# A change to a kernel

A Trainium2 kernel in raw Bass. Each change is traced through the code before it is run; then its result is given, and at the end why.

## The inputs

From the reference program:

~~~python
kernel_name = 'mk_recurrent_d1_jaxref_r8_c19768'
_drawn_inputs = setup_inputs
def setup_inputs(seed: int=0):
    np.random.seed(seed)
    _w = jnp.asarray
    def _L0_attn_setup():
        import jax, jax.numpy as jnp
        import numpy as np
        B, S, E, H = (2, 256, 256, 16)
        NOPE, ROPE, VD = (128, 64, 128)
        QH = NOPE + ROPE
        LORA = 64
        ROPE_THETA = 10000.0
        EPS = 1e-06
        def _rope(xp, cos, sin):
            d2 = xp.shape[-1] // 2
            x1, x2 = (xp[..., :d2], xp[..., d2:])
            return jnp.concatenate([x1 * cos - x2 * sin, x2 * cos + x1 * sin], axis=-1)
        key = jax.random.key(seed)
        ks = jax.random.split(key, 5)
        sd = lambda n: 1.0 / np.sqrt(n)
        return {'x': jax.random.normal(ks[0], (B, S, E), jnp.float32), 'wq': jax.random.normal(ks[1], (E, H * QH), jnp.float32) * sd(E), 'wkv_a': jax.random.normal(ks[2], (E, LORA + ROPE), jnp.float32) * sd(E), 'wkv_b': jax.random.normal(ks[3], (LORA, H * (NOPE + VD)), jnp.float32) * sd(LORA), 'wo': jax.random.normal(ks[4], (H * VD, E), jnp.float32) * sd(H * VD), 'kv_norm_scale': jnp.ones((LORA,), jnp.float32)}
    _L0_attn_in = _L0_attn_setup()
    def _L0_ffn_setup():
        import jax, jax.numpy as jnp
        import numpy as np
        HIDDEN = 256
        INTER = 704
        B, S = (2, 256)
        def _ternary(key, shape):
            return jax.random.randint(key, shape, -1, 2).astype(jnp.float32)
        key = jax.random.key(seed)
        ks = jax.random.split(key, 7)
        x = jax.random.normal(ks[0], (B, S, HIDDEN), dtype=jnp.float32)
        gate_w = _ternary(ks[1], (INTER, HIDDEN))
        up_w = _ternary(ks[2], (INTER, HIDDEN))
        down_w = _ternary(ks[3], (HIDDEN, INTER))
        gate_s = jax.random.uniform(ks[4], (INTER,), minval=0.01, maxval=0.1, dtype=jnp.float32)
        up_s = jax.random.uniform(ks[5], (INTER,), minval=0.01, maxval=0.1, dtype=jnp.float32)
        down_s = jax.random.uniform(ks[6], (HIDDEN,), minval=0.01, maxval=0.1, dtype=jnp.float32)
        return {'x': x, 'gate_w': gate_w, 'up_w': up_w, 'down_w': down_w, 'gate_s': gate_s, 'up_s': up_s, 'down_s': down_s}
    _L0_ffn_in = _L0_ffn_setup()
    _d = {'L0_attn_x': _L0_attn_in['x'], 'L0_attn_wq': _L0_attn_in['wq'], 'L0_attn_wkv_a': _L0_attn_in['wkv_a'], 'L0_attn_wkv_b': _L0_attn_in['wkv_b'], 'L0_attn_wo': _L0_attn_in['wo'], 'L0_attn_kv_norm_scale': _L0_attn_in['kv_norm_scale'], 'L0_ffn_gate_w': _L0_ffn_in['gate_w'], 'L0_ffn_up_w': _L0_ffn_in['up_w'], 'L0_ffn_down_w': _L0_ffn_in['down_w'], 'L0_ffn_gate_s': _L0_ffn_in['gate_s'], 'L0_ffn_up_s': _L0_ffn_in['up_s'], 'L0_ffn_down_s': _L0_ffn_in['down_s']}
    _x0 = _d['L0_attn_x']
    _d['L0_attn_x'] = jax.random.normal(jax.random.fold_in(jax.random.key(seed), 1), (1, 2048, 256), dtype=_x0.dtype)
    del _x0
    return _d
def setup_inputs(seed=0):
    import zlib
    import numpy as np
    out = dict(_drawn_inputs(seed))
    spreads = {'L0_attn_kv_norm_scale': (1.0, 0.6)}
    factors = {'L0_ffn_up_s': 2.809}
    for name, (base, spread) in spreads.items():
        noise = np.random.default_rng([zlib.crc32(name.encode()), seed]).standard_normal(out[name].shape)
        drawn = base * np.exp(spread * noise) if base else spread * noise
        out[name] = jnp.asarray(drawn.astype(out[name].dtype))
    for name, factor in factors.items():
        out[name] = (out[name] * factor).astype(out[name].dtype)
    return out
~~~

## The kernel

This version passes the check below. Parts that the changes do not touch are left out, as marked.

~~~python
from contextlib import ExitStack
import concourse.bass as bass
import concourse.mybir as mybir
F32 = mybir.dt.float32
F32R = mybir.dt.float32r
F16 = mybir.dt.float16
BF16 = mybir.dt.bfloat16
ALU = mybir.AluOpType
ACT = mybir.ActivationFunctionType
AX = mybir.AxisListType
P = 128
S, E = 2048, 256
H, NOPE, ROPE, VD, LORA = 16, 128, 64, 128, 64
# ... lines 14 to 17 left out
NT = S // P
KE = E // P
BANK = 512
BLK = BANK // P
NG = NT // BLK
PAIRS = H // 2
# ... lines 24 to 28 left out
HALF = NT // 2
PU = 2 * HALF
NU = PAIRS * PU
W0 = HALF * P
W12 = (HALF + 1) * P
TILE_ORDER = [t for k in range(HALF) for t in (NT - 1 - k, k)]
def tile_of(u, m):
    k = u % HALF
    return k if m == 2 else NT - 1 - k
def head_of(u):
    return u // HALF % 2
def width(u, m):
    k = u % HALF
    return (W0, (HALF - k) * P, (k + 1) * P)[m]
def first_key(m):
    return W0 if m == 1 else 0
def banks(u, m):
    n1 = -(-width(u, 1) // BANK)
    return (range(0, 2), range(2, 2 + n1), range(2 + n1, SBANKS))[m]
# ... lines 48 to 60 left out
    def after(self, kind, name):
        return self.counts[self.at[name]][kind]
# ... lines 63 to 66 left out
    def after(self, name):
        return self.index[name]
SETUP_ORDER = [("xT", 0, 0), ("xT", 0, 1), ("xT", 1, 0), ("xT", 1, 1), ("kv", 0), ("wqT", 0), ("xT", 2, 0), ("xT", 2, 1), ("kv", 1),
               ("wkvT", 0), ("xT", 3, 0), ("xT", 3, 1), ("pe3", 0), ("kv", 2), ("wabs", 0), ("kv", 3), ("K", 0, "B"), ("K", 0, "A"),
               ("pe0", 0), ("lat3", 0), ("K", 1, "B"), ("K", 1, "A"), ("lat0", 0), ("K", 2, "B"), ("K", 2, "A"),
               ("K", 3, "B"), ("K", 3, "A")]
WARM_UP = 44
SETUP_BANKS = 6
KIND = {"wqT": BY_ACT, "wkvT": BY_ACT, "wabs": SPLIT, "wvo": SPLIT, "xT": SPLIT, "K": SPLIT, "kv": BY_ACT}
KIND.update({f"pe{g}": BY_ACT for g in range(NG)})
KIND.update({f"lat{g}": SPLIT for g in range(NG)})
KIND.update({f"outT{q}": SPLIT for q in range(NG)})
KIND.update({f"outP{q}{h}": BY_DVE for q in range(NG) for h in "ab"})
FFN_UP = [("up", w, k, half) for w in range(2) for k in range(KE) for half in range(2)]
FFN_DOWN = [("down", i) for i in range(IT // 2)]
FFN_PREP = FFN_UP + FFN_DOWN
KIND.update({"up": SPLIT, "down": SPLIT})
JOBS_BEFORE = {0: ["outP0a", "outP0b"], 1: ["outT1"], 3: ["outP1a", "outP1b"], 4: ["outT2"], 6: ["outP2a", "outP2b"],
               7: ["outT3"], 9: ["outP3a"], 10: ["outP3b"]}
JOBS_OWN = {10: ["wvo"], 14: ["outT0"]}
# ... lines 87 to 95 stand in the diff
    if u in JOBS_FIRST:
        jobs += [(name, 0) for name in JOBS_FIRST[u]]
    if 0 <= u < NU:
        last = pair == PAIRS - 1
        if pair > 0:
            jobs += [(name, pair - 1) for name in JOBS_BEFORE.get(k, ())]
        jobs += [(name, pair) for name in (JOBS_OWN_LAST if last else JOBS_OWN).get(k, ())]
        if last:
            done = sum(n for i, n in FFN_COUNT.items() if i < k)
            jobs += FFN_PREP[done:done + FFN_COUNT.get(k, 0)]
        else:
            jobs += [(name, pair + 1) for name in JOBS_NEXT.get(k, ())]
    assert len(jobs) <= 2
    return jobs
# ... lines 110 to 113 left out
for u in range(-1, NU):
    for name in jobs_at(u):
        MAIN.add(name, KIND[name[0]])
MAIN_END = dict(MAIN.count)
for name in OUT_LAST:
# ... lines 119 to 121 left out
def after(kind, name):
    return slots_of(name).after(kind, name)
GROUP_ORDER = (3, 0, 2, 1)
def rope(g):
    return [f"rope{g}.{i}" for i in range(3)]
def side(h, g):
    return [f"{h}{g}hi", f"{h}{g}lo"]
POOL_KEY = [[f"rms{n}"] + [f"kr{n}.{i}" for i in range(6)] for n in range(NG)]
POOL_W = ["wpe_hi", "wpe_lo", "wkvs"]
POOL_SETUP = ["half", "ones", "ident0", "ident", "wkvs0", "wvT0", "v1", "identb", "mask0", "mask"] + [
    f"rstd{n}" for n in range(NG)] + [(w, 0) for w in POOL_W] + POOL_KEY[0] + POOL_KEY[1] + [(r, 0) for r in rope(3)] + POOL_KEY[2] + [
    (r, 0) for r in rope(0)] + POOL_KEY[3]
POOL_NEXT = {2: ["wpe_hi"], 3: ["wpe_lo"], 4: ["wkvs"], 7: rope(3)[:2], 8: [rope(3)[2], "A3hi"], 9: ["A3lo"], 10: rope(0)[:2],
             11: [rope(0)[2], "A0hi"], 12: ["A0lo", "B3hi"], 13: ["B3lo", rope(2)[0]], 14: rope(2)[1:], 15: side("A", 2) + ["B0hi"]}
POOL_OWN = {0: ["B0lo", rope(1)[0]], 1: rope(1)[1:], 2: side("A", 1), 3: side("B", 2), 4: side("B", 1)}
# ... lines 137 to 144 stand in the diff
    own = POOL_FIRST if pair == 0 else POOL_OWN_LAST if last else POOL_OWN
    steps = [(name, pair) for name in own.get(k, ())]
    if last:
        steps += POOL_FFN.get(k, [])
    else:
# ... lines 150 to 155 stand in the diff
def group_no(g, pair):
    return NG * pair + GROUP_ORDER.index(g)
def scores_through(u, m=2):
    return 3 * u + m + 1
def queries_free(head, g, pair):
    if pair == 0:
        return 0
    return scores_through((pair - 1) * PU + head * HALF + (HALF // 2 if g in (3, 0) else HALF) - 1)
def mla_gated_ffn_kernel(nc, x, wq, wkv_a, wkv_b, wo, kv_scale, gate_w, up_w, down_w, gate_s, up_s,
                         down_s, cos_in, sin_in, cosT_in, sinT_in, out):
    with ExitStack() as ctx:
        def sem(name):
            return ctx.enter_context(nc.semaphore(name))
        def sb(name, shape, dt=F32, where=ctx):
            return where.enter_context(nc.sbuf_tensor(name, shape, dt))
        xT_hi = sb("xT_hi", [P, KE, S], F32R)
        xT_lo = sb("xT_lo", [P, KE, S], F32R)
        acc = sb("acc", [P, NT, E])
        ident = sb("ident", [P, P])
# ... lines 175 to 182 stand in the diff
        wq_sb = ab("wq_sb", [P, KE, QW])
        wpe_hi = ab("wpe_hi", [P, KE, 2, ROPE], F32R)
        wpe_lo = ab("wpe_lo", [P, KE, 2, ROPE], F32R)
        wqT = ab("wqT", [P, 2, KE, P])
# ... lines 187 to 189 left out
        QA_hi, QA_lo = ab("QA_hi", [P, S], F32R), ab("QA_lo", [P, S], F32R)
        KA_hi, KA_lo = ab("KA_hi", [P, S], F32R), ab("KA_lo", [P, S], F32R)
        KB_hi, KB_lo = ab("KB_hi", [P, S], F32R), ab("KB_lo", [P, S], F32R)
        QB_hi, QB_lo = ab("QB_hi", [P, S], F32R), ab("QB_lo", [P, S], F32R)
# ... lines 194 to 215 left out
        ss = ub("ss", [P, NT])
        ms_eps = ub("ms_eps", [P, NT])
        rms = ub("rms", [P, NT])
        setup.close()
# ... lines 220 to 228 stand in the diff
        v = ab("v", [P, NT, VW + 1], F16)
        ones = ab("ones", [P, 1])
        wvT = ab("wvT", [P, 2, 2, P])
# ... lines 232 to 247 left out
        down_raw = fb("down_raw", [P, KE, IT * P])
# ... lines 249 to 254 left out
        silu_g = fb("silu_g", [P, 2, BANK])
        hid = fb("hid", [P, 2, BANK])
        hid_hi = fb("hid_hi", [P, 2, IT, BANK], F32R)
        x_in = fb("x_in", [P, NT, E])
        hid_lo = fb("hid_lo", [P, 2, IT, BANK], F32R)
        gate = fb("gate", [P, 2, 2, E])
        y = fb("y", [P, 2, 2, E])
        ffn.close()
        s_ps = ctx.enter_context(nc.psum_tensor("s_ps", [P, SBANKS, BANK], F32))
# ... lines 264 to 270 stand in the diff
        pool_done = sem("pool_done")
        dve_setup = sem("dve_setup")
        xn_done, kcat_done, wkva_done = sem("xn_done"), sem("kcat_done"), sem("wkva_done")
        var_ready, ms_ready = sem("var_ready"), sem("ms_ready")
        queries_split = sem("queries_split")
        swapped = sem("swapped")
# ... lines 277 to 283 stand in the diff
        hid_hi_done, hid_lo_done = sem("hid_hi_done"), sem("hid_lo_done")
        down_ready, gate_done = sem("down_ready"), sem("gate_done")
        gated, y_done = sem("gated"), sem("y_done")
        stored = [sem("stored0"), sem("stored1")]
        x_again = sem("x_again")
# ... lines 289 to 299 left out
            return s_ps[:, b[0]:b[-1] + 1, :].rearrange("p b c -> p (b c)")[:, 0:width(u, m)]
        def prob_of(u, m):
            w1 = width(u, 1)
# ... lines 303 to 316 stand in the diff
            return pool_done if m == 0 else lo_dve
        block = ctx.enter_context(nc.Block())
        @block.sync
        def _(sp):
            xv = x[0].rearrange("(t p) d -> p t d", p=P)
            for n in range(NG):
                sp.dma_start(acc[:, BLK * n:BLK * n + BLK, :], xv[:, BLK * n:BLK * n + BLK, :]).then_inc(x_loaded[n], 16)
            def load(pair):
                wqv = wq.rearrange("(k e) n -> e k n", k=KE)
                sp.dma_start(wq_sb[:], wqv[:, :, pair * QW:(pair + 1) * QW]).then_inc(wq_loaded, 16)
                sp.dma_start(wkv_sb[:], wkv_b[:, pair * KVW:(pair + 1) * KVW]).then_inc(wkv_loaded, 16)
            def load_wo(pair):
                wov = wo.rearrange("(h d) n -> d h n", d=VD)
                sp.dma_start(wo_sb[:], wov[:, pair * 2:pair * 2 + 2, :]).then_inc(wo_loaded, 16)
            def load_ffn():
                whole = INTER // P
                rest = INTER - whole * P
                sp.wait_ge(pool_done, POOL.after("down_zero"))
                for w, src in enumerate((gate_w, up_w)):
                    sp.dma_start(up_raw[:, w, 0:whole, :], src[0:whole * P, :].rearrange("(t p) e -> p t e", p=P)).then_inc(ffn_loaded, 16)
                    sp.dma_start(up_raw[0:rest, w, whole, :], src[whole * P:INTER, :]).then_inc(ffn_loaded, 16)
                for w, src in enumerate((gate_s, up_s)):
                    with nc.allow_non_contiguous_dma(reason="scales, one value to a partition"):
                        sp.dma_start(up_scale[:, w, 0:whole], src[0:whole * P].rearrange("(t p) -> p t", p=P)).then_inc(ffn_loaded, 16)
                        sp.dma_start(up_scale[0:rest, w, whole:whole + 1], src[whole * P:INTER].rearrange("(p o) -> p o", o=1)).then_inc(ffn_loaded, 16)
# ... lines 342 to 347 stand in the diff
                n = group_no(g, pair)
                if n >= 1:
                    before = GROUP_ORDER[(n - 1) % NG], (n - 1) // NG
                    sp.wait_ge(pool_done, POOL.after((f"rope{before[0]}.2", before[1])))
                for i in range(4):
                    a, b = slice(i * half, (i + 1) * half), slice((i ^ 1) * half, (i ^ 1) * half + half)
# ... lines 354 to 366 stand in the diff
                pair, k = divmod(u, PU)
                turn(u, 0)
                for name in jobs_at(u - 1):
                    if name[0].startswith("pe"):
# ... lines 371 to 376 stand in the diff
                    load(pair + 1)
# ... lines 378 to 384 stand in the diff
            yv = out[0].rearrange("(t p) d -> p t d", p=P)
            for u in range(2 * NG):
                sp.wait_ge(y_done, u + 1)
                sp.dma_start(yv[:, 2 * u:2 * u + 2, :], y[:, u % 2]).then_inc(stored[u % 2], 16)
            for done in stored:
                sp.wait_ge(done, 16 * NG)
        @block.tensor
        def _(pe_eng):
            def slot(name):
# ... lines 394 to 397 left out
                if i >= ring:
                    freed = "act" if order.kinds[i - ring] == BY_ACT else "dve"
                    pe_eng.wait_ge(act_freed if freed == "act" else dve_freed, order.counts[i - ring][freed])
                elif order is MAIN and i == 0:
                    pe_eng.wait_ge(act_freed, SETUP.count["act"])
                    pe_eng.wait_ge(dve_freed, SETUP.count["dve"])
# ... lines 404 to 414 left out
            def prep_job(name, pair):
                ps = slot((name, pair))
                if name == "wqT":
                    pe_eng.wait_ge(wq_loaded, 16 * (pair + 1))
# ... lines 419 to 422 left out
                elif name == "wkvT":
                    pe_eng.wait_ge(pool_done, POOL.after(("wkvs", pair)))
                    for i in range(4):
                        last = nc.tensor.transpose(ps[:, i * P:(i + 1) * P], wkvs[:, i * P:(i + 1) * P], ident[:])
                elif name == "wabs":
                    pe_eng.wait_ge(act_freed, after("act", ("wkvT", pair)))
# ... lines 429 to 432 left out
                elif name.startswith("lat"):
                    pe_eng.wait_ge(dve_freed, after("dve", ("wabs", pair)))
                    c = query_cols(int(name[3:]))
                    last = exact(ps, [(wabs_hi[:, k, :], wabs_lo[:, k, :], xT_hi[:, k, c], xT_lo[:, k, c]) for k in range(KE)])
                else:
                    g = int(name[2:])
                    pe_eng.wait_ge(pool_done, POOL.after(("wpe_lo", pair)))
                    if pair == 0:
                        pe_eng.wait_ge(dve_freed, after("dve", ("xT", g, KE - 1)))
                    c = query_cols(g)
# ... lines 443 to 445 left out
            def out_job(name, pair):
                ps = slot((name, pair))
                if name == "wvo":
                    pe_eng.wait_ge(wo_loaded, 16 * (pair + 1))
# ... lines 450 to 454 left out
                if name.startswith("outT"):
                    pe_eng.wait_ge(norm_done, pair * PU + HALF + 2 * q + 2)
                    for j in range(BLK):
                        last = nc.tensor.transpose(ps[:, j * P:(j + 1) * P], o_pair[:, TILE_ORDER[4 * q + j], :], ident[:])
                else:
                    pe_eng.wait_ge(dve_freed, after("dve", (f"outT{q}", pair)))
# ... lines 461 to 465 left out
            def ffn_job(name):
                ps = slot(name)
                if name in FFN_UP:
                    _, w, k, half = name
                    pe_eng.wait_ge(pool_done, POOL.after(f"up_scaled{w}"))
                    for j in range(IT // 2):
                        last = nc.tensor.transpose(ps[:, j * P:(j + 1) * P], up_raw[:, w, half * (IT // 2) + j, k * P:(k + 1) * P], ident[:])
                else:
                    pe_eng.wait_ge(pool_done, POOL.after("down_scaled"))
# ... lines 475 to 479 left out
            def job(name):
                if name in FFN_PREP:
                    ffn_job(name)
                elif name[0].startswith("out") or name[0] == "wvo":
                    out_job(*name)
                else:
                    prep_job(*name)
            def scores(u, m):
                pair, k = divmod(u, HALF)
                pair //= 2
                head, t, w, k0 = head_of(u), tile_of(u, m), width(u, m), first_key(m)
                if u >= 1:
                    pe_eng.wait_ge(exp_done, scores_through(u - 1, max(i for i in range(3) if set(banks(u - 1, i)) & set(banks(u, m)))))
                if k % (HALF // 2) == 0 and m != 1:
                    g = t // BLK
                    pe_eng.wait_ge(dve_freed, after("dve", (f"lat{g}", pair)))
                    if pair == 0 and head == 0 and g in GROUP_ORDER[:2]:
                        pe_eng.wait_ge(queries_split, GROUP_ORDER.index(g) + 1)
                    else:
                        pe_eng.wait_ge(pool_done, POOL.after((f"{'AB'[head]}{g}lo", pair)))
                q = slice(t * P, (t + 1) * P)
                for i, b in enumerate(banks(u, m)):
                    c0 = i * BANK
                    c = min(BANK, w - c0)
                    ends = c0 + c == w and m > 0
                    for j, (a, kk) in enumerate(((Q_hi, K_hi), (Q_hi, K_lo), (Q_lo, K_hi))):
                        mm = nc.tensor.matmul(s_ps[:, b, 0:c], a[head][:, q], kk[head][:, k0 + c0:k0 + c0 + c],
                                              start=(j == 0), stop=(j == 2 and not ends))
                    if ends:
# ... lines 509 to 515 stand in the diff
                pT = turned_of(u, m)
                c0 = (LORA + 1) * (m // 2)
                whole, part = o_ps[:, c0:c0 + LORA + 1], o_ps[:, c0:c0 + LORA]
                for b in range(n):
                    kb = first_key(m) // P + b
                    nc.tensor.matmul(whole, pT[:, b, :], v[:, kb, 0:LORA + 1], start=(m != 1 and b == 0), stop=False)
                    nc.tensor.matmul(part, pT[:, b, :], v[:, kb, LORA + 1:VW], start=False, stop=False)
                    last = nc.tensor.matmul(whole, pT[:, n + b, :], v[:, kb, 0:LORA + 1], start=False, stop=(m > 0 and b == n - 1))
                last.then_inc(pv_done, 1)
            def setup_job(name):
                ps = slot(name)
                n = name[1]
                if name[0] == "xT":
                    k = name[2]
                    pe_eng.wait_ge(xn_done, BLK * (n + 1))
                    for j in range(BLK):
                        last = nc.tensor.transpose(ps[:, j * P:(j + 1) * P], acc[:, BLK * n + j, k * P:(k + 1) * P], ident[:])
                elif name[0] == "kv":
                    pe_eng.wait_ge(wkva_done, 2)
                    pe_eng.wait_ge(dve_freed, after("dve", ("xT", n, KE - 1)))
                    for j in range(BLK):
                        last = exact(ps[:, j * P:(j + 1) * P], [(*a, wkva_hi[:, k, :], wkva_lo[:, k, :]) for k, a in enumerate(x_tile(BLK * n + j))])
                else:
                    c = 0 if name[2] == "B" else LORA
                    pe_eng.wait_ge(kcat_done, n + 1)
                    pe_eng.wait_ge(pool_done, POOL.after(f"kr{n}.5"))
# ... lines 542 to 544 left out
            pe_eng.wait_ge(pool_done, POOL.after("ident"))
# ... lines 546 to 552 left out
            pe_eng.wait_ge(dve_freed, SETUP.count["dve"])
            for u in range(-1, NU + 1):
                if u + 1 < NU:
                    scores(u + 1, 0)
# ... lines 557 to 569 stand in the diff
                    if j >= 2:
                        pe_eng.wait_ge(hid_done, j - 1)
                    if j == 0:
                        pe_eng.wait_ge(exp_done, 3 * NU)
                        pe_eng.wait_ge(dve_freed, after("dve", FFN_DOWN[-1]))
                    c = slice(n * BANK, (n + 1) * BANK)
# ... lines 576 to 580 left out
                    if j < len(OUT_LAST):
                        out_job(*OUT_LAST[j])
            def down(n):
                pe_eng.wait_ge(hid_lo_done, IT * (n + 1))
                if n == 0:
                    pe_eng.wait_ge(norm_done, NU)
                for tp in range(2):
                    u = 2 * n + tp
                    if u >= 2:
                        pe_eng.wait_ge(gate_done, u - 1)
# ... lines 591 to 597 left out
            for n in range(1, NG):
                gate_up(n)
                down(n - 1)
            down(NG - 1)
        @block.scalar
        def _(act):
# ... lines 604 to 608 left out
            def prep_job(name, pair):
                ps = slot_of((name, pair))
                if name == "wqT":
                    copy(wqT[:].rearrange("p h k e -> p (h k e)"), ps).then_inc(act_freed, 1)
                elif name == "wkvT":
# ... lines 614 to 616 left out
                    copy(wvT[:, pair % 2, 1, LORA:P], blocks[:, 1, 1, 0:LORA]).then_inc(act_freed, 1)
                elif name == "wabs":
                    copy(wabs_hi[:].rearrange("p k c -> p (k c)"), ps[:, 0:KE * P]).then_inc(hi_done, 1)
                elif name.startswith("lat"):
                    g = int(name[3:])
                    c = query_cols(g)
# ... lines 623 to 626 left out
                else:
                    n = group_no(int(name[2:]), pair)
                    if n >= 1:
                        before = GROUP_ORDER[(n - 1) % NG], (n - 1) // NG
                        act.wait_ge(swapped, 64 * n)
                        act.wait_ge(pool_done, POOL.after((f"rope{before[0]}.0", before[1])))
                    copy(q_pe[:], ps).then_inc(act_freed, 1)
            def out_job(name, pair):
                if name == "wvo":
                    copy(wvo_hi[:], slot_of((name, pair))[:, 0:E]).then_inc(hi_done, 1)
                elif name.startswith("outT"):
                    copy(oT_hi[:], slot_of((name, pair))).then_inc(hi_done, 1)
            def ffn_job(name):
# ... lines 640 to 646 stand in the diff
                    c = IT // 2 * P
                    copy(upT_hi[:, w, k, half * c:(half + 1) * c], ps[:, 0:c]).then_inc(hi_done, 1)
                else:
                    i = name[1]
                    copy(downT_hi[:, 2 * i:2 * i + 2, :].rearrange("p t e -> p (t e)"), ps).then_inc(hi_done, 1)
            def job(name):
                if name in FFN_PREP:
                    ffn_job(name)
                elif name[0].startswith("out") or name[0] == "wvo":
                    out_job(*name)
                else:
                    prep_job(*name)
            def exponentials(u, m):
                act.wait_ge(max_ready, 2 * u + 1 + m // 2)
                if u >= 1:
                    act.wait_ge(lo_sem(m), lo_count(u - 1, 2 if m == 1 and u % HALF == 0 else m))
                r = (2 * u + m // 2) % 4
# ... lines 664 to 682 stand in the diff
                    copy(xT_hi[:, k, n * BANK:(n + 1) * BANK], slot_of(name)).then_inc(hi_done, 1)
                elif name[0] == "kv":
                    n = name[1]
                    copy(kraw[:, BLK * n:BLK * n + BLK, :].rearrange("p t c -> p (t c)"), slot_of(name)).then_inc(act_freed, 1)
                elif name[0] == "K":
                    _, n, which = name
                    copy(K_hi["AB".index(which)][:, n * BANK:(n + 1) * BANK], slot_of(name)).then_inc(hi_done, 1)
                else:
                    prep_job(*name)
            for u in range(NU + 1):
                if u < NU:
# ... lines 694 to 704 stand in the diff
                act.wait_ge(hid_done, j + 1)
                if n >= 2:
                    act.wait_ge(down_ready, 2 * (n - 1))
                copy(hid_hi[:, n % 2, it, :], hid[:, j % 2, :]).then_inc(hid_hi_done, 1)
# ... lines 709 to 714 left out
            for j in range(NG * IT):
# ... lines 716 to 719 left out
                if j < len(OUT_LAST):
                    out_job(*OUT_LAST[j])
# ... lines 722 to 726 left out
            hidden_hi(NG * IT - 1)
            for u in range(2 * NG - 4, 2 * NG):
                out_gate(u)
        @block.vector
        def _(dve):
# ... lines 732 to 736 left out
            def lo_of(name, dst, hi, cols=slice(0, BANK)):
# ... lines 738 to 741 left out
            def lat_lo(name):
                c = query_cols(int(name[0][3:]))
# ... lines 744 to 747 left out
            def out_job(name, pair):
                if name == "wvo":
# ... lines 750 to 761 left out
            def ffn_job(name):
                if name in FFN_UP:
# ... lines 764 to 769 left out
            def job(name):
                if name in FFN_PREP:
                    ffn_job(name)
                elif name[0].startswith("out") or name[0] == "wvo":
                    out_job(*name)
                elif name[0] == "wabs":
                    wabs_lo_of(name)
                elif name[0].startswith("lat"):
                    lat_lo(name)
            def row_max(u, m):
                src = score_bank(u, m)
                r = (2 * u + m // 2) % 4
                dve.wait_ge(scores_ready, scores_through(u, m))
# ... lines 783 to 789 left out
            def prob_low(u, m):
                w = width(u, m)
                both = halves_of(u, m)
                dve.wait_ge(prob_hi, scores_through(u, m))
                nc.vector.tensor_tensor(both[:, w:2 * w], prob_of(u, m), both[:, 0:w], ALU.subtract).then_inc(lo_dve, 1)
            def normalise(u):
# ... lines 796 to 798 left out
                dve.wait_ge(pv_done, scores_through(u))
                nc.vector.reciprocal(rinv[:, u % 2, :], o[:, :, LORA]).then_inc(recip_done, 1)
                dve.wait_ge(recip_done, u + 1)
                if pair > 0 and k < HALF and k % 2 == 0:
                    dve.wait_ge(slot_ready, after("ready", (f"outT{k // 2}", pair - 1)))
                nc.vector.tensor_tensor(o_pair[:, high:(low - 1 if low else None):low - high, head * LORA:(head + 1) * LORA],
                                        o[:, :, 0:LORA], rinv[:, u % 2, :].unsqueeze(2).to_broadcast([P, 2, LORA]), ALU.mult).then_inc(norm_done, 1)
# ... lines 806 to 814 left out
            def normalise_x(n):
                dve.wait_ge(pool_done, POOL.after(f"rstd{n}"))
                for t in range(BLK * n, BLK * n + BLK):
                    nc.vector.tensor_scalar(acc[:, t, :], acc[:, t, :], mv[:, t, 0:1], rstd[:, t:t + 1],
                                            ALU.subtract, ALU.mult).then_inc(xn_done, 1)
            def x_lo(n):
                for k in range(KE):
                    c = slice(n * BANK, (n + 1) * BANK)
                    lo_of(("xT", n, k), xT_lo[:, k, c], f32(xT_hi[:, k, c]))
            def squares(n):
                tiles = slice(BLK * n, BLK * n + BLK)
                ckv = kraw[:, tiles, 0:LORA]
                dve.wait_ge(act_freed, after("act", ("kv", n)))
                then_wait(nc.vector.tensor_tensor(sq[:], ckv, ckv, ALU.mult))
                then_wait(nc.vector.tensor_reduce(ss[:, tiles], sq[:], AX.X, ALU.add))
                nc.vector.tensor_scalar(ms_eps[:, tiles], ss[:, tiles], 1.0 / LORA, EPS_RMS, ALU.mult, ALU.add).then_inc(ms_ready, 1)
            def values_and_keys(n):
                tiles = slice(BLK * n, BLK * n + BLK)
                dve.wait_ge(pool_done, POOL.after(f"rms{n}"))
                then_wait(nc.vector.tensor_tensor(kn[:, tiles, :], kraw[:, tiles, 0:LORA],
                                                  rms[:, tiles].unsqueeze(2).to_broadcast([P, BLK, LORA]), ALU.mult))
                then_wait(nc.vector.tensor_copy(v[:, tiles, 0:LORA], kn[:, tiles, :]))
                nc.vector.tensor_tensor(v[:, tiles, LORA + 1:VW], kn[:, tiles, :], v[:, tiles, 0:LORA], ALU.subtract)
                nc.vector.tensor_scalar(kcat[:, tiles, 0:LORA], kn[:, tiles, :], SCALE, None, ALU.mult)
                nc.vector.tensor_scalar(kcat[:, tiles, 2 * LORA:3 * LORA], kn[:, tiles, :], SCALE, None, ALU.mult).then_inc(kcat_done, 1)
            def keys_lo(n):
                c = slice(n * BANK, (n + 1) * BANK)
                for i, which in ((1, "B"), (0, "A")):
                    lo_of(("K", n, which), K_lo[i][:, c], f32(K_hi[i][:, c]))
            def split_first(g):
                c = query_cols(g)
                src = pe[0:LORA, group_no(g, 0) % 2, :]
                dve.wait_ge(pool_done, POOL.after((f"rope{g}.2", 0)))
# ... lines 848 to 853 left out
            dve.wait_ge(consts_loaded, 64)
# ... lines 855 to 884 left out
            for u in range(-1, NU + 2):
                if u >= 2:
                    normalise(u - 2)
# ... lines 888 to 899 stand in the diff
                tiles = slice(2 * u, 2 * u + 2)
                dve.wait_ge(gate_done, u + 1)
                if u >= 2:
                    dve.wait_ge(stored[u % 2], 16 * (u // 2))
                nc.vector.tensor_tensor(y[:, u % 2], gate[:, u % 2], acc[:, tiles, :], ALU.mult).then_inc(gated, 1)
# ... lines 905 to 908 left out
            for j in range(NG * IT):
# ... lines 910 to 912 left out
                nc.vector.tensor_tensor(hid[:, j % 2, :], s_ps[:, 2 * (j % 2) + 1, :], silu_g[:, j % 2, :], ALU.mult).then_inc(hid_done, 1)
                if j < len(OUT_LAST):
                    out_job(*OUT_LAST[j])
# ... lines 916 to 918 left out
            for u in range(2 * NG - 4, 2 * NG):
                finish(u)
        @block.gpsimd
        def _(pool):
            def run(name, issue, *waits):
                value = POOL.after(name)
                if value > 1:
                    pool.wait_ge(pool_done, value - 1)
                for s, n in waits:
                    pool.wait_ge(s, n)
                issue().then_inc(pool_done, 1)
            def tt(dst, a, b, op):
                return lambda: nc.gpsimd.tensor_tensor(dst, a, b, op)
            def memset(ap, value):
                return lambda: nc.gpsimd.memset(ap, value)
            def weight_step(name, pair):
                pew = wq_sb[:].rearrange("p k (h c) -> p k h c", h=2)[:, :, :, NOPE:NOPE + ROPE]
                if name == "wpe_hi":
                    free = ((slot_ready, after("ready", ("pe1", pair - 1))),) if pair > 0 else ()
                    run((name, pair), tt(wpe_hi[:], pew, ones[:].unsqueeze(2).unsqueeze(3).to_broadcast([P, KE, 2, ROPE]), ALU.mult),
                        (wq_loaded, 16 * (pair + 1)), *free)
                elif name == "wpe_lo":
                    run((name, pair), tt(wpe_lo[:], pew, wpe_hi[:].bitcast(F32), ALU.subtract))
                else:
                    free = ((slot_ready, after("ready", ("wkvT", pair - 1))),) if pair > 0 else ()
                    run((name, pair), tt(wkvs[0:LORA, :], wkv_sb[:], scale_sb[:].to_broadcast([LORA, KVW]), ALU.mult),
                        (wkv_loaded, 16 * (pair + 1)), (consts_loaded, 64), *free)
# ... lines 946 to 958 stand in the diff
                head, g = "AB".index(name[0]), int(name[1])
                rows = slice(head * LORA, (head + 1) * LORA)
                c = query_cols(g)
                src = pe[rows, group_no(g, pair) % 2, :]
                if name.endswith("hi"):
                    free = ((scores_ready, queries_free(head, g, pair)),) if pair > 0 else ()
                    run((name, pair), tt(Q_hi[head][rows, c], src, ones[rows, :].to_broadcast([LORA, BANK]), ALU.mult), *free)
                else:
                    run((name, pair), tt(Q_lo[head][rows, c], src, Q_hi[head][rows, c].bitcast(F32), ALU.subtract))
            def ffn_step(name):
                if name == "up_zero":
                    run(name, memset(up_raw[:, :, IT - 1, :], 0.0))
                elif name == "up_scale_zero":
                    run(name, memset(up_scale[:], 0.0))
                elif name == "down_zero":
                    run(name, memset(down_raw[:, :, INTER:IT * P], 0.0))
                elif name == "down_scaled":
                    run(name, tt(down_raw[:], down_raw[:], down_scale[:].unsqueeze(2).to_broadcast([P, KE, IT * P]), ALU.mult), (ffn_loaded, 16 * 10))
                else:
                    w = int(name[-1])
                    run(name, tt(up_raw[:, w], up_raw[:, w], up_scale[:, w, :].unsqueeze(2).to_broadcast([P, IT, E]), ALU.mult), (ffn_loaded, 16 * 10))
            def step(name):
                if isinstance(name, str):
                    ffn_step(name)
                elif name[0].startswith("rope"):
                    rope_step(*name)
                elif name[0] in POOL_W:
# ... lines 986 to 988 left out
            def prob_low(u):
                both = halves_of(u, 0)
                run(("low", u), tt(both[:, W0:2 * W0], prob0[:], both[:, 0:W0], ALU.subtract), (prob_hi, scores_through(u, 0)))
            def rotate(name, src, dst, c_buf, s_buf, n, *waits):
# ... lines 993 to 999 left out
                run(name(0), tt(whole(c_buf), whole(src), table(cos_sb, 2), ALU.mult), *waits)
                run(name(1), tt(part(s_buf, 0), part(src, 1), table(sin_sb, 1), ALU.mult))
                run(name(2), tt(part(s_buf, 1), part(src, 0), table(sin_sb, 1), ALU.mult))
                run(name(3), tt(part(dst, 0), part(c_buf, 0), part(s_buf, 0), ALU.subtract))
                run(name(4), tt(part(dst, 1), part(c_buf, 1), part(s_buf, 1), ALU.add))
            def key_scale(n):
                c = slice(BLK * n, BLK * n + BLK)
                run(f"rms{n}", tt(rms[:, c], ms_eps[:, c], minus_half[:], ALU.pow), (ms_ready, n + 1))
            def rotate_key(n):
                c = slice(BLK * n, BLK * n + BLK)
                rotate(lambda i: f"kr{n}.{i}", kraw[:, c, LORA:P], krot[:, c, :], krope_c[:, c, :], krope_s[:, c, :], n,
                       (act_freed, after("act", ("kv", n))), (consts_loaded, 64))
                run(f"kr{n}.5", lambda: nc.gpsimd.tensor_scalar(kcat[:, c, LORA:2 * LORA], krot[:, c, :], SCALE, 1.0, ALU.mult, ALU.mult))
            run("half", memset(minus_half[:], -0.5))
            run("ones", memset(ones[:], 1.0))
            run("ident0", memset(ident[:], 0.0))
            run("ident", lambda: nc.gpsimd.affine_select(out=ident[:], in_=ident[:], compare_op=ALU.not_equal, fill=1.0,
                                                         base=0, pattern=[[-1, P]], channel_multiplier=1))
            run("wkvs0", memset(wkvs[LORA:P, :], 0.0))
            run("wvT0", memset(wvT[:], 0.0))
            run("v1", memset(v[:, :, LORA:LORA + 1], 1.0))
            run("identb", lambda: nc.gpsimd.tensor_copy(identb[:], ident[:]))
            run("mask0", memset(mask[:], 0.0))
            run("mask", lambda: nc.gpsimd.affine_select(out=mask[:], in_=mask[:], compare_op=ALU.is_ge, fill=MASKED,
                                                        base=0, pattern=[[-1, P]], channel_multiplier=1))
            for n in range(NG):
                c = slice(BLK * n, BLK * n + BLK)
                run(f"rstd{n}", tt(rstd[:, c], var_eps[:, c], minus_half[:], ALU.pow), (var_ready, n + 1))
# ... lines 1028 to 1033 left out
            for name in rope(3):
# ... lines 1035 to 1037 left out
            for name in rope(0):
# ... lines 1039 to 1041 left out
            for u in range(NU):
# ... lines 1043 to 1072 left out
        args.append(nc.dram_tensor(name, (P, S), F32, kind="ExternalInput").ap())
# ... lines 1074 to 1077 left out
~~~

## The check

Each version is built for the chip and then run in the instruction-level simulator with its race detector on. The run must end, and the outputs must be finite and agree with the reference within bounds. A version can fail by a data race, a semaphore race, a deadlock, NaN or inf, wrong values, a read of memory that it has not written, or a refusal by the build. The simulator fills memory that was never written with NaN and refuses most reads of bytes that still belong to an earlier tile. The race detector takes semaphore waits and drains, with what follows from them, as order. Queue order serves between TensorE's matmuls and transposes, except in the row-tile case below; on another engine it does not order a compute instruction's write after an earlier compute instruction's read, whatever the distance. It also counts as data races, when nothing orders them, two engines on one PSUM bank and 32-partition quadrant, reads included; two matmuls from different row tiles of one tiling mode into one bank and quadrant; and two Pool instructions in which different Q7 cores both read or both write the same 16 partitions, the cores being counted from each operand's start partition. A wait on an engine's compute instruction covers its earlier compute instructions. Most reads of SBUF or PSUM bytes last written under another tensor's name are refused, padding included.

## Change 1, to the kernel above

~~~diff
--- before.py
+++ after.py
@@ -87,9 +87,9 @@
 JOBS_NEXT = {2: ["wqT"], 5: ["pe3"], 7: ["wkvT"], 8: ["pe0"], 9: ["wabs"], 11: ["pe2", "lat3"], 12: ["lat0"], 13: ["pe1"],
              14: ["lat2"], 15: ["lat1"]}
 JOBS_FIRST = {-1: ["pe2"], 0: ["pe1", "lat2"], 1: ["lat1"]}
-JOBS_OWN_LAST = {10: ["wvo"], 12: ["outT0"], 14: ["outP0a", "outP0b"], 15: ["outT1"]}
-FFN_COUNT = {5: 1, 7: 1, 8: 2, 9: 1, 11: 2, 12: 1, 13: 2, 15: 1}
-OUT_LAST = [(name, PAIRS - 1) for name in ("outP1a", "outP1b", "outT2", "outP2a", "outP2b", "outT3", "outP3a", "outP3b")]
+JOBS_OWN_LAST = {10: ["wvo"], 12: ["outT0"], 14: ["outP0a", "outP0b"]}
+FFN_COUNT = {7: 1, 8: 2, 9: 1, 11: 2, 12: 1, 13: 2, 15: 2}
+OUT_LAST = [(name, PAIRS - 1) for name in ("outT1", "outP1a", "outP1b", "outT2", "outP2a", "outP2b", "outT3", "outP3a", "outP3b")]
 def jobs_at(u):
     pair, k = divmod(u, PU)
     jobs = []
@@ -137,8 +137,8 @@
 POOL_FIRST = {0: side("B", 3) + side("B", 0), 1: rope(2), 2: side("A", 2) + rope(1)[:1], 3: rope(1)[1:] + side("A", 1),
               5: side("B", 2), 6: side("B", 1)}
 POOL_NEXT_FIRST = {4: POOL_W}
-POOL_OWN_LAST = {0: ["B0lo", rope(1)[0]], 1: rope(1)[1:], 2: side("A", 1), 3: side("B", 2), 5: side("B", 1)}
-POOL_FFN = {2: ["up_zero", "up_scale_zero", "down_zero"], 4: ["up_scaled0"], 6: ["up_scaled1"], 7: ["down_scaled"]}
+POOL_OWN_LAST = {0: ["B0lo", rope(1)[0]], 1: rope(1)[1:], 2: side("A", 1), 3: side("B", 2), 4: side("B", 1)}
+POOL_FFN = {4: ["up_zero", "up_scale_zero", "down_zero"], 6: ["up_scaled0"], 7: ["up_scaled1"], 8: ["down_scaled"]}
 def steps_at(u):
     pair, k = divmod(u, PU)
     last = pair == PAIRS - 1
@@ -150,6 +150,8 @@
         late = {**{i: n for i, n in POOL_NEXT.items() if i > 4}, **POOL_NEXT_FIRST} if pair == 0 else POOL_NEXT
         steps += [(name, pair + 1) for name in late.get(k, ())]
     return steps
+TABLES_AT = {u: (int(name[0][4]), name[1]) for u in range(NU) for name in steps_at(u)
+             if not isinstance(name, str) and name[0].startswith("rope") and name[0].endswith(".0")}
 POOL = Steps(POOL_SETUP + [name for u in range(NU) for name in [("low", u)] + steps_at(u)])
 def query_cols(g):
     return slice(g * BANK, (g + 1) * BANK)
@@ -175,8 +177,8 @@
         attn = ExitStack()
         def ab(name, shape, dt=F32):
             return sb(name, shape, dt, attn)
-        cosT = ab("cosT", [P, S])
-        sinT = ab("sinT", [P, S])
+        cosT = ab("cosT", [P, 2, BANK])
+        sinT = ab("sinT", [P, 2, BANK])
         q_pe = ab("q_pe", [P, BANK])
         q_swap = ab("q_swap", [P, BANK])
         pe = ab("pe", [P, 2, BANK])
@@ -220,9 +222,9 @@
         prob0 = ab("prob0", [P, W0])
         prob12 = ab("prob12", [P, W12])
         hl0 = ab("hl0", [P, 2, 2 * W0], F16)
-        hl12 = ab("hl12", [P, 2 * W12], F16)
+        hl12 = ab("hl12", [P, 2, 2 * W12], F16)
         pT0 = ab("pT0", [P, 2, 2 * HALF, P], F16)
-        pT12 = ab("pT12", [P, 2 * (HALF + 1), P], F16)
+        pT12 = ab("pT12", [P, 2, 2 * (HALF + 1), P], F16)
         o_pair = ab("o_pair", [P, NT, P])
         oT_hi = ab("oT_hi", [P, BANK], F32R)
         oT_lo = ab("oT_lo", [P, BANK], F32R)
@@ -264,7 +266,7 @@
         slot_ps = ctx.enter_context(nc.psum_tensor("slot_ps", [P, 2, BANK], F32))
         o_ps = ctx.enter_context(nc.psum_tensor("o_ps", [P, BANK], F32))
         x_loaded = [sem(f"x_loaded{n}") for n in range(NG)]
-        consts_loaded, tables_loaded = sem("consts_loaded"), sem("tables_loaded")
+        consts_loaded, tables_loaded = sem("consts_loaded"), [sem("tables_loaded0"), sem("tables_loaded1")]
         wq_loaded, wkv_loaded, wo_loaded = sem("wq_loaded"), sem("wkv_loaded"), sem("wo_loaded")
         slot_ready, hi_done = sem("slot_ready"), sem("hi_done")
         act_freed, dve_freed = sem("act_freed"), sem("dve_freed")
@@ -277,7 +279,7 @@
         scores_ready, part_done, max_ready = sem("scores_ready"), sem("part_done"), sem("max_ready")
         exp_done, prob_hi = sem("exp_done"), sem("prob_hi")
         lo_dve = sem("lo_dve")
-        turned0, turned1, turned2 = [sem("turned0_even"), sem("turned0_odd")], sem("turned1"), sem("turned2")
+        turned0, turned1, turned2 = [[sem(f"turned{m}_even"), sem(f"turned{m}_odd")] for m in range(3)]
         pv_done, recip_done, norm_done = sem("pv_done"), sem("recip_done"), sem("norm_done")
         ffn_loaded = sem("ffn_loaded")
         gu_ready, silu_done, hid_done = sem("gu_ready"), sem("silu_done"), sem("hid_done")
@@ -303,14 +305,14 @@
             return (prob0[:], prob12[:, 0:w1], prob12[:, w1:W12])[m]
         def halves_of(u, m):
             w1 = width(u, 1)
-            return (hl0[:, u % 2, :], hl12[:, 0:2 * w1], hl12[:, 2 * w1:2 * W12])[m]
+            return (hl0[:, u % 2, :], hl12[:, u % 2, 0:2 * w1], hl12[:, u % 2, 2 * w1:2 * W12])[m]
         def turned_of(u, m):
             n1 = width(u, 1) // P
-            return (pT0[:, u % 2], pT12[:, 0:2 * n1, :], pT12[:, 2 * n1:2 * (HALF + 1), :])[m]
+            return (pT0[:, u % 2], pT12[:, u % 2, 0:2 * n1, :], pT12[:, u % 2, 2 * n1:2 * (HALF + 1), :])[m]
         def turned_sem(u, m):
-            return (turned0[u % 2], turned1, turned2)[m]
-        def turned_count(u, m):
-            return 16 * (u // 2 + 1) if m == 0 else 16 * (u + 1)
+            return (turned0, turned1, turned2)[m][u % 2]
+        def turned_count(u):
+            return 16 * (u // 2 + 1)
         def lo_count(u, m):
             return POOL.after(("low", u)) if m == 0 else 2 * u + m
         def lo_sem(m):
@@ -342,6 +344,13 @@
                 sp.dma_start(down_raw[:, :, 0:INTER], down_w.rearrange("(k p) i -> p k i", p=P)).then_inc(ffn_loaded, 16)
                 with nc.allow_non_contiguous_dma(reason="scales, one value to a partition"):
                     sp.dma_start(down_scale[:], down_s.rearrange("(k p) -> p k", p=P)).then_inc(ffn_loaded, 16)
+            def load_tables(g, pair):
+                n = group_no(g, pair)
+                if n >= 2:
+                    before = GROUP_ORDER[(n - 2) % NG], (n - 2) // NG
+                    sp.wait_ge(pool_done, POOL.after((f"rope{before[0]}.1", before[1])))
+                sp.dma_start(cosT[:, n % 2, :], cosT_in[:, query_cols(g)]).then_inc(tables_loaded[n % 2], 16)
+                sp.dma_start(sinT[:, n % 2, :], sinT_in[:, query_cols(g)]).then_inc(tables_loaded[n % 2], 16)
             def swap(g, pair):
                 half = ROPE // 2
                 sp.wait_ge(act_freed, after("act", (f"pe{g}", pair)))
@@ -354,13 +363,13 @@
                     sp.dma_start(q_swap[a, :], q_pe[b, :]).then_inc(swapped, 16)
             def turn(u, m):
                 sp.wait_ge(lo_sem(m), lo_count(u, m))
-                if m == 0 and u >= 2:
-                    sp.wait_ge(pv_done, scores_through(u - 2, 0))
-                elif m > 0 and u >= 1:
-                    sp.wait_ge(pv_done, scores_through(u - 1, 2 if u % HALF == 0 else m))
+                if u >= 2:
+                    sp.wait_ge(pv_done, scores_through(u - 2, 2 if m == 1 and u % HALF < 2 else m))
                 sp.dma_start_transpose(turned_of(u, m), halves_of(u, m)).then_inc(turned_sem(u, m), 16)
             load(0)
             load_wo(0)
+            load_tables(3, 0)
+            load_tables(0, 0)
             swap(3, 0)
             swap(0, 0)
             for u in range(NU):
@@ -371,6 +380,8 @@
                         swap(int(name[0][2:]), name[1])
                 turn(u, 1)
                 turn(u, 2)
+                if u + 1 in TABLES_AT:
+                    load_tables(*TABLES_AT[u + 1])
                 if pair < PAIRS - 1 and k == 0:
                     sp.wait_ge(slot_ready, after("ready", ("wabs", pair)))
                     sp.wait_ge(pool_done, POOL.after(("wkvs", pair)))
@@ -378,7 +389,7 @@
                 if pair < PAIRS - 1 and k == 11:
                     sp.wait_ge(slot_ready, after("ready", ("wvo", pair)))
                     load_wo(pair + 1)
-                if pair == PAIRS - 1 and k == 3:
+                if pair == PAIRS - 1 and k == 5:
                     load_ffn()
             sp.wait_ge(pv_done, 3 * NU)
             sp.dma_start(x_in[:], xv).then_inc(x_again, 16)
@@ -509,7 +520,7 @@
                         mm = nc.tensor.matmul(s_ps[:, b, c - P:c], identb[:], mask[:], start=False, stop=True)
                 mm.then_inc(scores_ready, 1)
             def weigh(u, m):
-                pe_eng.wait_ge(turned_sem(u, m), turned_count(u, m))
+                pe_eng.wait_ge(turned_sem(u, m), turned_count(u))
                 if m == 0 and u >= 1:
                     pe_eng.wait_ge(norm_done, u)
                 n = width(u, m) // P
@@ -557,13 +568,13 @@
                     scores(u + 1, 1)
                 if u >= 1:
                     weigh(u - 1, 0)
-                    weigh(u - 1, 1)
-                for name in jobs_at(u):
-                    job(name)
                 if u + 1 < NU:
                     scores(u + 1, 2)
                 if u >= 1:
+                    weigh(u - 1, 1)
                     weigh(u - 1, 2)
+                for name in jobs_at(u):
+                    job(name)
             def gate_up(n):
                 for it in range(IT):
                     j = n * IT + it
@@ -640,7 +651,6 @@
                 ps = slot_of(name)
                 if name == FFN_UP[0]:
                     act.wait_ge(pool_done, POOL.after(("B1lo", PAIRS - 1)))
-                if name == FFN_UP[2]:
                     act.wait_ge(scores_ready, scores_through((PAIRS - 1) * PU + HALF - 1))
                 if name in FFN_UP:
                     _, w, k, half = name
@@ -664,19 +674,15 @@
                 nc.scalar.activation(prob_of(u, m), score_bank(u, m), ACT.Exp, bias=neg_max[:, r:r + 1]).then_inc(exp_done, 1)
             def prob_high(u, m):
                 act.wait_ge(exp_done, scores_through(u, m))
-                if m == 0 and u >= 2:
-                    act.wait_ge(turned_sem(u - 2, 0), turned_count(u - 2, 0))
-                elif m > 0 and u >= 1:
-                    act.wait_ge(turned_sem(u - 1, m), turned_count(u - 1, m))
-                    if m == 1 and u % HALF == 0:
-                        act.wait_ge(turned_sem(u - 1, 2), turned_count(u - 1, 2))
+                if u >= 2:
+                    act.wait_ge(turned_sem(u - 2, m), turned_count(u - 2))
+                    if m == 1 and u % HALF < 2:
+                        act.wait_ge(turned_sem(u - 2, 2), turned_count(u - 2))
                 copy(halves_of(u, m)[:, 0:width(u, m)], prob_of(u, m)).then_inc(prob_hi, 1)
             act.dma_start(wkva_sb[:], wkv_a.rearrange("(k e) c -> e k c", k=KE)).then_inc(consts_loaded, 16)
             act.dma_start(cos_sb[:], cos_in.rearrange("(t p) d -> p t d", p=P)).then_inc(consts_loaded, 16)
             act.dma_start(sin_sb[:], sin_in.rearrange("(t p) d -> p t d", p=P)).then_inc(consts_loaded, 16)
             act.dma_start(scale_sb[:], kv_scale.rearrange("(l o) -> l o", o=1)).then_inc(consts_loaded, 16)
-            act.dma_start(cosT[:], cosT_in).then_inc(tables_loaded, 16)
-            act.dma_start(sinT[:], sinT_in).then_inc(tables_loaded, 16)
             for name in SETUP_ORDER:
                 if name[0] == "xT":
                     _, n, k = name
@@ -694,11 +700,11 @@
                     exponentials(u, 0)
                     exponentials(u, 1)
                     prob_high(u, 0)
-                    prob_high(u, 1)
                     exponentials(u, 2)
                 for name in jobs_at(u - 1):
                     job(name)
                 if u < NU:
+                    prob_high(u, 1)
                     prob_high(u, 2)
             def hidden_hi(j):
                 n, it = divmod(j, IT)
@@ -888,12 +894,12 @@
                 if u + 1 < NU:
                     row_max(u + 1, 0)
                     row_max(u + 1, 1)
+                if u <= NU:
+                    for name in jobs_at(u - 1):
+                        job(name)
                 if 0 <= u < NU:
                     prob_low(u, 1)
                     prob_low(u, 2)
-                if u <= NU:
-                    for name in jobs_at(u - 1):
-                        job(name)
                 if u + 1 < NU:
                     row_max(u + 1, 2)
             def finish(u):
@@ -946,13 +952,13 @@
             def rope_step(name, pair):
                 g, i = int(name[4]), int(name[6])
                 n = group_no(g, pair)
-                c = query_cols(g)
                 turned = pe[:, n % 2, :]
                 if i == 0:
                     done = ((queries_split, n - 1),) if 2 <= n < 4 else ()
-                    run((name, pair), tt(turned, q_pe[:], cosT[:, c], ALU.mult), (act_freed, after("act", (f"pe{g}", pair))), (tables_loaded, 32), *done)
+                    run((name, pair), tt(turned, q_pe[:], cosT[:, n % 2, :], ALU.mult), (act_freed, after("act", (f"pe{g}", pair))),
+                        (tables_loaded[n % 2], 32 * (n // 2 + 1)), *done)
                 elif i == 1:
-                    run((name, pair), tt(q_swap[:], q_swap[:], sinT[:, c], ALU.mult), (swapped, 64 * (n + 1)))
+                    run((name, pair), tt(q_swap[:], q_swap[:], sinT[:, n % 2, :], ALU.mult), (swapped, 64 * (n + 1)))
                 else:
                     run((name, pair), tt(turned, turned, q_swap[:], ALU.add))
             def split_step(name, pair):
~~~

### Trace

1. Hunks in order.
- Job tables: `outT1` of the last pair moves to `OUT_LAST`; `FFN_COUNT` is redistributed.
- Pool tables: side B1 of the last pair moves to k=4; FFN steps move to 4, 6, 7, 8.
- `TABLES_AT`: a new map from unit to (group, pair).
- `cosT`, `sinT`: [P, S] becomes [P, 2, BANK].
- `hl12`, `pT12` gain a parity dimension.
- `tables_loaded` becomes two semaphores; `turned1` and `turned2` become parity pairs; `turned_count` loses m.
- SP: `load_tables`, new `turn` waits, `load_ffn` at k==5.
- PE: `weigh(u-1, 1)` and the jobs move after `scores(u+1, 2)`.
- ACT: the FFN wait moves to `FFN_UP[0]`; `prob_high` waits for u-2; `prob_high(u, 1)` moves after the jobs; table DMAs are removed.
- DVE: jobs go before `prob_low`.
- Pool: rope reads two-slot tables.

2. Job counts. `FFN_COUNT` sums 1+2+1+2+1+2+2 = 11, and `FFN_UP` (8) plus `FFN_DOWN` (IT=6, so 3) is 11. Last-pair lengths: k=7 outT3+1, k=8 2, k=9 outP3a+1, k=10 outP3b+wvo, k=11 2, k=12 outT0+1, k=13 2, k=14 2, k=15 2. `assert len(jobs) <= 2` holds. `OUT_LAST` has 9 entries against 24 values of j. `outT1` rewriting `oT_hi` follows its own slot_ready, and so PE's earlier outP0b reads.

3. Table slots. Could two rope `.0` steps share a unit, so that the dict loses one? For pair 0, rope2.0 is at u=1 and rope1.0 at u=2. Later loads are at k=7, 10, 13 and k=0 of the next pair, all distinct. Groups 3 and 0 of pair 0 are loaded before the loop. No unit 0 entry exists, and `u + 1 in TABLES_AT` reaches all of them.

4. Table semaphore and reuse. For n=0 two DMAs give 32 on slot 0, and rope3.0 waits 32*(0+1). For n=2, SP first waits `rope3.1`, the last reader of slot 0, then adds 32; rope2.0 waits 64. The last, n=31, waits 32*16=512 on slot 1, filled by 16 loads. The next increments follow the completed rope that held the previous wait, so there is no foreign increment. `.1` reads `sinT` behind the wait of `.0` on the same engine. The full count is required, as the Trainium skill's DMA page demands.

5. Can the table loads deadlock? The tightest case is the start. rope2.0 sits at pool step 1 after ("low", 1), and its load is at the end of SP iteration 0, after `turn(0, 2)`. That needs lo of unit 0, hence `prob_high(0, 2)`, which follows ACT's jobs_at(-1) = pe2. SP's swap(2) waits for pe2's act_freed and rope0.2, also reachable. ACT's pe1 in iteration 1 waits rope2.0, which needs low(1), hence `prob_high(1, 0)`, issued before the jobs. It is satisfiable. At k=14, SP's swap of pe1 waits rope2.2 of step 14, whose tables came at the end of k=12 and whose swap came at k=12.

6. `hl12` overlap. Width 1 is (8-k) tiles. At k=4, m=1 occupies 0..1024 elements, inside unit u-2's m=1 (0..1536). m=2 occupies 1024..2304, which meets u-2's m=1 tail. Is that tail guarded? `prob_high(u, 1)` waited turned1 of u-2 earlier on ACT, and `prob_high(u, 2)` waits turned2. At k=0, u-2 has k=6 and width 2, so m=1 (0..2048) covers part of its m=2; `if m == 1 and u % HALF < 2` adds that wait. At k=1, u-2 has k=7 and width 1, also covered. At k=2 (width 6 over 8) none is needed.

7. `pT12` has the same geometry. `turn(u, 2)` waits `scores_through(u - 2, 2)`, covering the three weighs; `turn(u, 1)` takes 2 when k<2. DVE writes of the low half follow `prob_hi`, which follows ACT's turned waits. On turned1[parity], the next 16 comes after pv_done of u-2, and after the lo chain behind ACT's wait. The first count is 16, and the last, u=127, is 16*64. One SP stream issues all transposes, so the skill's two-stream warning does not apply.

8. PE/ACT/DVE order. At PE iteration u, `scores(u+1, 2)` needs exp_done of unit u, from ACT iteration u before its jobs. `weigh(u-1, *)` needs the turns of u-1. Jobs of u then go out, and ACT consumes them in iteration u+1 after its exponentials, whose maxima come from DVE iteration u. DVE's SPLIT jobs wait on ACT's hi_done, before either engine's prob part 1. No cycle appears. `exp_done`, `prob_hi` and `pv_done` still rise in order 0, 1, 2, and `lo_dve` in order 1, 2.

9. Do the scores still get their queries with jobs later? The scores needing lat are k%4==0. Pair 0: lat2 at u=0 and lat1 at u=1 precede PE iteration 3, which issues unit 4. Later pairs: lat3 at 11 and lat0 at 12 precede k=0. lat1 at k=15 overwrites queries of head B; `scores(u+1, 2)` for unit 15 went out in iteration 14. Closed.

10. `prob12` is single. `exponentials(u, m)` waits lo_dve of u-1, with m=2 when k==0; this covers ACT's own earlier read, because DVE waited `prob_hi`. `neg_max` ring: slot reuse after two units follows `prob_low(u-1, 2)`.

11. FFN overlay. Tables now take 8192 B, so later attention buffers up to `prob0` move down 8192 B. If the FFN set begins at the tables, `up_raw` (12288) and the down buffer reach over `q_pe`, `pe` and `wq_sb`. The zero steps now follow B1lo within k=4, the last reader of `pe`; `load_ffn` waits `down_zero`. `wq_sb` was last read by wqT and wpe_lo, long before. `upT` then reaches head A's operands sooner: `FFN_UP[0]` now waits B1lo and head A's last scores, and runs at k=7 after unit 8's scores. up_scaled0 is at pool step 6, after the k=5 load (10 DMAs, 160).

12. Later overlay: `x_in` waits pv_done 3*NU, and `hid_hi` writes trail exp_done 3*NU. `o_pair`, still read by `OUT_LAST`, moves by -8192+4608+4608 = +1024 B, away from the FFN end. Buffers declared in cut lines cannot be placed exactly; setup buffers stay below the shifted `v`.

13. Space grows by 1024 B net: 8192 saved, 9216 added. The total cannot be formed because lines 187-189 and 194-215 are left out; the printed sizes suggest a fairly full SBUF, so a refusal remains possible. The operands are ordinary: rows of 2 KiB for the table DMAs, and Pool reads SBUF only.

14. No fault was found. The riskiest access is the write of `hl12`'s m=1 part at k<2, closed by `act.wait_ge(turned_sem(u - 2, 2), turned_count(u - 2))`. The remaining doubt is the unseen space total and overlay placement. Forecast: the version should pass.

Verdict before the run: it passes the check (chance of passing: 77 in 100).

### Result

The version passed the check. It also gave the right result on a Trainium2 chip.

## Why change 1 passed

A near version failed with a data race:

~~~text
RaceCondition: Single-core race (core 0)
WRITE(down_raw) without proper synchronization with prior op READ(pe) which is Pool instruction #408, but this WRITE is only synchronized with Pool instructions through #406. The current op is SDMA packets on HWDGE queue of SP (qSPDynamicHW) engines 0,1,2,3,4,5,6,7,8,9,10,11,12,13,14,15 (#576 on engine 0).
Prior Instruction I-20379 :  PL TensorTensor wait:S[pool_done]>=402 out=[dt.float32r@QB_lo_set+132096:[[2048, 64], [1, 512]]] in=[dt.float32@pe_set+65536:[[1024, 64], [1, 512]], dt.float32@QB_hi_set+132096:[[2048, 64], [1, 512]]] op=AluOpType.subtract  update:S[pool_done]++1
[cut]
~~~

From that version to this one:

~~~diff
--- before.py
+++ after.py
@@ -138,6 +138,6 @@
               5: side("B", 2), 6: side("B", 1)}
 POOL_NEXT_FIRST = {4: POOL_W}
-POOL_OWN_LAST = {0: ["B0lo", rope(1)[0]], 1: rope(1)[1:], 2: side("A", 1), 3: side("B", 2), 5: side("B", 1)}
-POOL_FFN = {2: ["up_zero", "up_scale_zero", "down_zero"], 4: ["up_scaled0"], 6: ["up_scaled1"], 7: ["down_scaled"]}
+POOL_OWN_LAST = {0: ["B0lo", rope(1)[0]], 1: rope(1)[1:], 2: side("A", 1), 3: side("B", 2), 4: side("B", 1)}
+POOL_FFN = {4: ["up_zero", "up_scale_zero", "down_zero"], 6: ["up_scaled0"], 7: ["up_scaled1"], 8: ["down_scaled"]}
 def steps_at(u):
     pair, k = divmod(u, PU)
@@ -390,5 +390,5 @@
                     sp.wait_ge(slot_ready, after("ready", ("wvo", pair)))
                     load_wo(pair + 1)
-                if pair == PAIRS - 1 and k == 3:
+                if pair == PAIRS - 1 and k == 5:
                     load_ffn()
             sp.wait_ge(pv_done, 3 * NU)
~~~

The dangerous place is the smaller `cosT` and `sinT`: together 8192 B instead of 16384 B, so `pe` moves down. Counted from the tables, it now spans 12288 to 16384. `down_raw` likely spans 12288 to 18432 behind the 12288 B `up_raw`; the overlay base is in lines left out. In the earlier kernel `pe` began at 20480, beyond that end, so the address gap protected the same early schedule.

The near version has the small tables and the early schedule. Its message names the pair: the `down_raw` DMA against a Pool read of `pe` writing `QB_lo`, waiting `pool_done` 402. By recount that is step 403, the last pair's `B2lo` at k=3 (head B's 64 partitions, `pe` slot 0). `load_ffn` at k==3 waited only for `down_zero` (400) and, through `turn(u, 0)`, for ("low", u) at 401, hence "only through #406" against #408.

Here `B1` moves to k=4, and the zero steps follow it there. Every `run` waits for the previous Pool step, so `POOL.after("down_zero")` covers both `B2lo` and `B1lo`. The load moves to k==5, and the scaled steps move after it. The rule, that a write from another engine needs a wait covering the earlier read, comes from the check and the message.

The trace in hindsight. The forecast was right. Step 11 decided it: "`load_ffn` waits `down_zero`", with the zero steps after `B1lo`, the last reader of `pe`; the near message confirms that overlay. No step's conclusion is proved false, but step 3's "Later loads are at k=7, 10, 13 and k=0 of the next pair" gives the units of the `.0` steps: by `if u + 1 in TABLES_AT` each load goes out one unit earlier, as step 5 says for k=12. Recounted and agreeing: 11 FFN jobs, 24 j values, 512 on `tables_loaded` slot 1, the 0..1536 and 1024..2304 ranges, 10 DMAs (160), 8192 saved against 9216 added. Steps 12 and 13 left overlay placement and the space total open because lines are left out; the build and the pass settle both for this version. Step 11's remark on head A's operands and `upT`, step 12's on setup buffers, and step 10's on the `neg_max` ring also rest partly on left-out lines.

To carry over. When a buffer in an overlaid region shrinks, recompute which later buffers now share bytes with the second phase, and check that that phase's writes onto each newly overlapped buffer are ordered after the buffer's last read.
